# A change to a kernel

A Trainium2 kernel in Tile. Each change is traced through the code before it is run; then its result is given, and at the end why.

## The inputs

The reference program's inputs, by name, type and shape:

~~~text
x: float32 [1, 256, 256, 128]
L0_conv_mask: float32 [1, 256, 256]
L0_conv_ln_w: float32 [128]
L0_conv_ln_b: float32 [128]
L0_conv_w_tri: float32 [128, 4]
L0_conv_w_q: float32 [128, 128]
L0_conv_w_k: float32 [128, 128]
L0_conv_w_v: float32 [128, 128]
L0_conv_w_g: float32 [128, 128]
L0_conv_b_g: float32 [128]
L0_conv_w_o: float32 [128, 128]
L0_conv_b_o: float32 [128]
L1_conv_Wa1: float32 [128, 16]
L1_conv_ba1: float32 [16]
L1_conv_Wa2: float32 [128, 16]
L1_conv_ba2: float32 [16]
L1_conv_Wb1: float32 [128, 16]
L1_conv_bb1: float32 [16]
L1_conv_Wb2: float32 [128, 16]
L1_conv_bb2: float32 [16]
L1_conv_ln2_g: float32 [16]
L1_conv_ln2_b: float32 [16]
L1_conv_Wg: float32 [128, 128]
L1_conv_bg: float32 [128]
L1_conv_Wz: float32 [16, 128]
L1_conv_bz: float32 [128]
L2_conv_ln_in_w: float32 [128]
L2_conv_ln_in_b: float32 [128]
L2_conv_Wga: float32 [128, 128]
L2_conv_bga: float32 [128]
L2_conv_Wla: float32 [128, 128]
L2_conv_bla: float32 [128]
L2_conv_Wgb: float32 [128, 128]
L2_conv_bgb: float32 [128]
L2_conv_Wlb: float32 [128, 128]
L2_conv_blb: float32 [128]
L2_conv_ln_o_w: float32 [128]
L2_conv_ln_o_b: float32 [128]
L2_conv_Wgo: float32 [128, 128]
L2_conv_bgo: float32 [128]
L2_conv_Wlo: float32 [128, 128]
L2_conv_blo: float32 [128]
L3_conv_w1: float32 [1, 9, 128, 1]
L3_conv_b1: float32 [1]
L3_conv_w2: float32 [1, 9, 128, 128]
L3_conv_b2: float32 [128]
~~~

## The kernel

This version passes the check below. Parts that the changes do not touch are left out, as marked.

~~~python
from contextlib import ExitStack
from functools import partial
import concourse.bass as bass
import concourse.tile as tile
from concourse import mybir
from concourse.masks import make_identity
from concourse._compat import with_exitstack
F32 = mybir.dt.float32
AF = mybir.ActivationFunctionType
ALU = mybir.AluOpType
AX = mybir.AxisListType
DRAM = bass.MemoryType.DRAM
PSUM = bass.MemoryType.PSUM
P = 128
N = 256
D = 128
T = N * N
SC = 2048
NSC = T // SC
CK = 512
NH = 4
HC = 32
# ... lines 23 to 25 left out
TAPS = 9
@with_exitstack
def kernel_body(ctx: ExitStack, tc: tile.TileContext, a: dict, out: bass.AP):
# ... lines 29 to 31 left out
    dram = ctx.enter_context(tc.tile_pool(name="dram", bufs=1, space=DRAM))
    def rows(name, n):
        return dram.tile([n, T + PAD], F32, name=name)[:, 0:T]
    xT = rows("xT", D)
    triD = dram.tile([5, T], F32, name="triD")
    rsD = dram.tile([1, T], F32, name="rsD")
    mbD = dram.tile([N, N], F32, name="mbD")
    x1T = rows("x1T", D)
    abD = rows("abD", 32)
    znD = rows("znD", 16)
    x2T = rows("x2T", D)
    aD = dram.tile([P, D, 2 * N], F32, name="aD")
    bD = dram.tile([P, D, 2 * N], F32, name="bD")
    vrD = dram.tile([1, T], F32, name="vrD")
    rs2D = dram.tile([1, T], F32, name="rs2D")
    rkD = dram.tile([1, T], F32, name="rkD")
    kD = rows("kD", D)
    x3T = rows("x3T", D)
    NP = N + 8
# ... lines 51 to 55 left out
    eD = dram.tile([1, N * NP], F32, name="eD")
    const = ctx.enter_context(tc.tile_pool(name="const", bufs=1))
    ident = const.tile([P, P], F32, name="ident")
    make_identity(nc, ident)
    ones = const.tile([P, P], F32, name="ones")
# ... lines 61 to 75 stand in the diff
        nc.gpsimd.affine_select(
            out=gmat, in_=gmat, compare_op=ALU.is_ge, fill=0.0, base=base,
            pattern=[[-4 * sign, 32], [0, 4]], channel_multiplier=sign,
        )
    gmat = gmat.rearrange("p a b -> p (a b)")
    epst = const.tile([P, 1], F32, name="epst")
    nc.vector.memset(epst, EPS)
    def weight(name):
        src = a[name]
        t = const.tile([src.shape[0], src.shape[1]], F32, name=name + "_sb")
        nc.gpsimd.dma_start(t, src)
        return t
    def column(name):
        src = a[name]
        t = const.tile([src.shape[0], 1], F32, name=name + "_sb")
        nc.gpsimd.dma_start(t, src.unsqueeze(1))
# ... lines 92 to 96 left out
    for i, n in enumerate(("q", "k", "v", "g", "tri")):
# ... lines 98 to 102 left out
    for t, b, i in ((u1, ub1, "1"), (u2, ub2, "2")):
        for j, ab in enumerate("ab"):
            nc.gpsimd.dma_start(t[:, 16 * j : 16 * j + 16], a[f"L1_conv_W{ab}{i}"])
            for q in range(4):
                nc.gpsimd.dma_start(
                    b[32 * q + 16 * j : 32 * q + 16 * j + 16, :], a[f"L1_conv_b{ab}{i}"].unsqueeze(1)
                )
# ... lines 110 to 122 stand in the diff
    w2 = const.tile([P, 6, D], F32, name="w2")
    b2w = const.tile([P, 6], F32, name="b2w")
    for i, n in enumerate(W2):
        nc.gpsimd.dma_start(w2[:, i, :], a[f"L2_conv_W{n}"])
        nc.gpsimd.dma_start(b2w[:, i : i + 1], a[f"L2_conv_b{n}"].unsqueeze(1))
    sel = const.tile([P, 32], F32, name="sel")
    nc.vector.tensor_tensor(sel, ident[:, 0:32], ident[:, 32:64], ALU.add)
    nc.vector.tensor_tensor(sel, sel, ident[:, 64:96], ALU.add)
    nc.vector.tensor_tensor(sel, sel, ident[:, 96:128], ALU.add)
# ... lines 132 to 136 left out
    nc.gpsimd.dma_start(b1, a["L3_conv_b1"].unsqueeze(0).to_broadcast([P, 1]))
    w2c = const.tile([P, D], F32, name="w2c")
    nc.gpsimd.dma_start(w2c, a["L3_conv_w2"][0, 4])
    b2 = column("L3_conv_b2")
    fill = const.tile([TAPS, 2, 8], F32, name="fill")
    nc.vector.memset(fill[:, 0, :], 0.0)
# ... lines 143 to 150 stand in the diff
                nc.tensor.transpose(dst[:, u, t_ * P : (t_ + 1) * P], src[:, t_, u * P : (u + 1) * P], ident)
    def gn_part(stats, lo, hi, name):
        mv = const.tile([P, 2], F32, name=name)
        nc.vector.bn_aggr(mv, stats[:, lo:hi, :].rearrange("p n s -> p (n s)"))
        return mv
    def gn_merge(a, b, wa, name):
        mv = const.tile([P, 2], F32, name=name)
        d = const.tile([P, 2], F32, name=name + "_d")
        nc.vector.tensor_tensor(d[:, 0:1], a[:, 0:1], b[:, 0:1], ALU.subtract)
        nc.vector.scalar_tensor_tensor(mv[:, 0:1], d[:, 0:1], wa, b[:, 0:1], ALU.mult, ALU.add)
        nc.vector.scalar_tensor_tensor(d[:, 1:2], d[:, 0:1], wa * (1 - wa), d[:, 0:1], ALU.mult, ALU.mult)
# ... lines 162 to 171 stand in the diff
        ) as sb:
            pm = ps.tile([P, 1], F32, name=name + "_pm")
            nc.tensor.matmul(pm, lhsT=gmat, rhs=mv[:, 0:1], start=True, stop=True)
            mean = const.tile([P, 1], F32, name=name + "_mean")
            nc.vector.tensor_copy(mean, pm)
            d = sb.tile([P, 1], F32, name=name + "_d")
            nc.vector.tensor_sub(d, mv[:, 0:1], mean)
            nc.vector.scalar_tensor_tensor(d, d, d, mv[:, 1:2], ALU.mult, ALU.add)
            pv = ps.tile([P, 1], F32, name=name + "_pv")
            nc.tensor.matmul(pv, lhsT=gmat, rhs=d, start=True, stop=True)
            sd = sb.tile([P, 1], F32, name=name + "_sd")
            nc.scalar.activation(sd, pv, AF.Sqrt, bias=epst)
            rstd = const.tile([P, 1], F32, name=name + "_rstd")
            nc.vector.reciprocal(rstd, sd)
        return mean, rstd
    stats_pool = ctx.enter_context(tc.tile_pool(name="stats", bufs=2))
    def new_stats(name):
        return stats_pool.tile([P, T // CK, 6], F32, name=name, tag="gn_stats")
    stats0 = new_stats("stats0")
    layer0 = ExitStack()
    l0 = layer0.enter_context(tc.tile_pool(name="l0", bufs=1))
    mbT = l0.tile([P, 2, N], F32, name="mbT")
    wf = w0[:, : 4 * D]
    wt = l0.tile([P, 32], F32, name="wt")
    cqkg = l0.tile([P, 3], F32, name="cqkg")
# ... lines 197 to 203 stand in the diff
    RES = NSC // 2 + 2
    with tc.tile_pool(name="x0", bufs=1) as xres, tc.tile_pool(name="p0", bufs=3) as sb:
        held = {s: xres.tile([P, SC], F32, name=f"x0_{s}") for s in range(RES, NSC)}
        with tc.tile_pool(name="p0ps", bufs=3, space=PSUM) as ps, tc.tile_pool(
            name="f0ps", bufs=2, space=PSUM
        ) as fps, tc.tile_pool(name="f0", bufs=1) as wk, tc.manual_schedule():
            xts, loaded = {}, {}
            def load0(s):
                if s < NSC:
                    xts[s] = sb.tile([P, 2, 8, D], F32, name="p0_x", tag="xt")
                    nc.sync.dma_start(
                        xts[s], x_tok[s * SC : (s + 1) * SC, :].rearrange("(c p k) d -> p c k d", p=P, k=8)
                    )
            def folds():
                nc.vector.tensor_scalar(mk, mk, -1.0, INF, ALU.add, ALU.mult)
                nc.gpsimd.dma_start(mbD.rearrange("(t p) n -> p t n", p=P), mk)
                pt = fps.tile([P, 2, N], F32, name="f0_mk", tag="f0")
# ... lines 221 to 223 left out
                pq = fps.tile([P, 3], F32, name="f0_pq", tag="f0")
                for j, i in enumerate((0, 1, 3)):
# ... lines 226 to 234 left out
                pc = fps.tile([P, 4 * D], F32, name="f0_pc", tag="f0")
# ... lines 236 to 238 left out
                pc = fps.tile([P, NH], F32, name="f0_pc", tag="f0")
                nc.tensor.matmul(pc, lhsT=cen, rhs=w0[:, 4 * D :], start=True, stop=True)
                pv = fps.tile([P, D + NH], F32, name="f0_pv", tag="f0")
# ... lines 242 to 244 left out
                nc.vector.tensor_copy(cv, pv[:, :D].unsqueeze(1).to_broadcast([P, 4, D]))
                nc.vector.tensor_copy(ctri, pv[:, D:])
                pb = fps.tile([P, 1], F32, name="f1_z", tag="f0")
                nc.tensor.matmul(pb, lhsT=wz0, rhs=ln2b, start=True, stop=True)
# ... lines 249 to 258 stand in the diff
                        pb2[:, i : i + 1], lhsT=w2[:, i, :], rhs=lnib if i < 5 else lnob, start=True, stop=True
                    )
                yield
                nc.vector.tensor_tensor(b2w, b2w, pb2, ALU.add)
# ... lines 263 to 265 left out
                for lo, hi in ((0, 4), (4, 6)):
                    pc = fps.tile([P, (hi - lo) * D], F32, name="f0_pc2", tag="f0")
# ... lines 268 to 272 left out
                pb2 = fps.tile([P, TAPS + 1], F32, name="f0_ps", tag="f0")
# ... lines 274 to 279 left out
                nc.vector.scalar_tensor_tensor(kcol[:, 1:2], pk, -1.0, b2, ALU.mult, ALU.subtract)
# ... lines 281 to 286 left out
            for s in range(NSC):
                xt = xts.pop(s)
                xc = held[s] if s in held else sb.tile([P, SC], F32, name="p0_xc", tag="xs")
# ... lines 290 to 308 left out
                if s == NSC - 2:
                    mv_first = gn_part(stats0, 0, T // CK - 4, "gn0_a")
# ... lines 311 to 315 left out
        loaded = {s: loaded[s] for s in fresh}
        def fetch():
            if to_load:
                s = to_load.pop(0)
                loaded[s] = sb.tile([P, SC], F32, name="p1_xc", tag="xs")
# ... lines 321 to 325 left out
        for _ in range(5):
# ... lines 327 to 340 left out
        G = 4
# ... lines 342 to 355 left out
        with tc.tile_pool(name="p1", bufs=2) as wk_sb, tc.tile_pool(
            name="p1ps", bufs=4, space=PSUM
        ) as ps, tc.tile_pool(name="p1pe", bufs=1, space=PSUM) as psE:
            mw = wk_sb.tile([P, 32], F32, name="p1_mw", bufs=1)
            nc.vector.tensor_scalar(mw, wt, mneg, None, ALU.mult)
            pw = ps.tile([P, 32], F32, name="p1_pw", bufs=1)
# ... lines 362 to 364 left out
            with tc.manual_schedule():
                sums, late = [], []
                def store_pair(s, c, tr, queue):
                    queue.dma_start(triD[:, s * SC + c * CK : s * SC + (c + 1) * CK], tr[32 * c : 32 * c + 5, :])
                for i, s in enumerate(order):
                    xc = held[s] if s in held else loaded[s]
                    sq = sb.tile([P, SC], F32, name="p1_sq", tag="xt")
# ... lines 372 to 388 left out
                    for c in range(4):
                        store = partial(store_pair, s, c, tr)
                        if c == 3 or i == NSC - 2 and c == 2 or i == NSC - 1 and c > 0:
                            late.append(store)
                        else:
                            store(nc.gpsimd)
                    while len(sums) > (i < NSC - 1):
                        j, sq = sums.pop(0)
                        for c in range(4):
                            nc.tensor.matmul(
                                e2[32 * c : 32 * c + 32, :], lhsT=slide[:, 31 - j : 63 - j],
                                rhs=sq[:, c * CK : (c + 1) * CK], start=(j == order[0]), stop=(j == order[-1]),
# ... lines 401 to 406 left out
                nc.scalar.activation(rs0, rs0, AF.Square, bias=off[:, 4:5])
                nc.vector.tensor_tensor(rs0, e2, rs0, ALU.subtract)
                nc.vector.tensor_scalar(rs0, rs0, 0.0, None, ALU.max)
                nc.scalar.activation(rs0, rs0, AF.Sqrt, bias=epst)
                nc.vector.reciprocal(rs0, rs0)
    stats1 = new_stats("stats1")
    rzD = dram.tile([N // 4, 16, N], F32, name="rzD")
# ... lines 414 to 422 stand in the diff
        ) as psM, ExitStack() as by_hand:
            groups = {}
            rows = {}
            def load_x(g):
                x = sb.tile([P, GT], F32, name="p2_x", bufs=5)
                nc.sync.dma_start(x, xT[:, g * GT : (g + 1) * GT])
                groups[g] = dict(x=x)
            def load_rs(g):
                rs = sb.tile([P, GT], F32, name="p2_rs", bufs=1)
                nc.sync.dma_start(rs, rsD[:, g * GT : (g + 1) * GT].to_broadcast([P, GT]))
# ... lines 433 to 436 left out
            def centre(g):
                t = groups[g]
                t["xn"] = sb.tile([P, GT], F32, name="p2_xn")
                nc.scalar.activation(t["xn"], t["x"], AF.Identity, bias=mneg)
# ... lines 441 to 444 left out
            def tiles(g):
                t = groups[g]
                t["q"] = sb.tile([P, GT], F32, name="p2_q")
                t["k"] = sb.tile([P, GT], F32, name="p2_k")
                t["v"] = sb.tile([P, GT // P, D], F32, name="p2_v", bufs=3)
                t["g"] = sb.tile([P, GT], F32, name="p2_g", bufs=3)
                t["u"] = sb.tile([P, GT], F32, name="p2_u", bufs=3)
# ... lines 452 to 488 left out
            def bias(i, p):
# ... lines 490 to 494 left out
            def weigh(i):
                e, _ = rows[i]
# ... lines 497 to 501 left out
            def attend(i0):
                g, r0_ = divmod(i0, G)
                t = groups[g]
                t["o"] = psM.tile([P, 2, N], F32, name="p2_o", tag="p2_mm")
                for r in (r0_, r0_ + 1):
                    e, _ = rows[g * G + r]
                    for u in range(2):
                        for h in range(NH):
                            hp = slice(h * HC, (h + 1) * HC)
# ... lines 511 to 516 left out
                for r in (r0_, r0_ + 1):
                    _, es = rows.pop(g * G + r)
                    for h in range(NH):
                        hp = slice(h * HC, (h + 1) * HC)
                        nc.tensor.matmul(
                            t["z"][hp, :], lhsT=hot[:, r, :], rhs=es[:, h, :], start=(r == 0), stop=(r == G - 1)
                        )
            def gate(i0):
                g, r = divmod(i0, G)
                t = groups[g]
                rs_ = slice(r * N, (r + 2) * N)
                nc.vector.scalar_tensor_tensor(
                    t["u"][:, rs_], t["g"][:, rs_], 1.0, t["o"].rearrange("p r n -> p (r n)"), ALU.add, ALU.mult
                )
                if r == 0:
# ... lines 532 to 542 stand in the diff
                t["rb"] = rb
            def divide(g):
                t = groups[g]
                nc.gpsimd.tensor_tensor(t["u"], t["u"], t["rb"], ALU.mult)
            def output(g, c):
                t = groups[g]
                x1 = t["x"][:, c * CK : (c + 1) * CK]
                pd = psM.tile([P, CK], F32, name="p2_mm")
                nc.tensor.matmul(pd, lhsT=woh, rhs=t["u"][:, c * CK : (c + 1) * CK], start=True, stop=True)
                nc.vector.scalar_tensor_tensor(x1, pd, b_o, x1, ALU.add, ALU.add)
            def close(g, c):
# ... lines 554 to 560 stand in the diff
            tri = eb.tile([P, NH, 2, N], F32, name="tri", tag="p2_e")
            nc.sync.dma_start(
                tri.rearrange("p h t n -> p (h t) n"),
                triD[:NH, :].rearrange("h (t p n) -> p (h t) n", p=P, n=N),
# ... lines 565 to 571 left out
            rb = psS.tile([P, 2, CK], F32, name="p2i_rb", tag="p2_S")
            for c in range(2):
                nc.tensor.matmul(
                    rb[:, c, :], lhsT=sel[32 * c : 32 * c + 32, 0:1].to_broadcast([32, P]),
# ... lines 576 to 578 left out
            for w in range(2):
                for u in range(2):
                    nc.tensor.transpose(
                        pt[:, u, :].rearrange("p (s c w) -> p w c s", c=4, w=2)[:, w],
                        rs0[:, w * N + u * P : w * N + (u + 1) * P], ident,
                    )
            rsT = eb.tile([P, 2, N], F32, name="p2_rsT", tag="p2_es", bufs=5)
            nc.scalar.copy(rsT, pt)
            tiles(0)
            nc.vector.tensor_tensor(xn, xn, rb.rearrange("p c t -> p (c t)"), ALU.mult)
# ... lines 589 to 610 left out
            for j in range(2 * NG + 5):
                g, half = divmod(j, 2)
                now = j < 2 * NG
                back = 0 <= j - 2 < 2 * NG
                nxt = g + 1 if g + 1 < NG else None
# ... lines 616 to 634 left out
                if half == 1 and g + 2 < NG:
# ... lines 636 to 638 left out
                if now:
                    if j:
                        scores(2 * j)
                        bias(2 * j, 0)
                        bias(2 * j, 1)
# ... lines 644 to 649 left out
                if now:
                    weigh(2 * j)
                    scores(2 * j + 1)
                    bias(2 * j + 1, 0)
                if nxt:
                    project(nxt, "q", half)
                if out:
                    output(*out)
                if now:
                    bias(2 * j + 1, 1)
                if nxt:
                    project(nxt, "k", half)
                    project(nxt, "v", half)
                    project(nxt, "g", half)
                if out:
# ... lines 665 to 678 stand in the diff
        nc.vector.tensor_scalar(bad, pn, P - 0.5, None, ALU.is_lt)
        nc.vector.tensor_tensor(flag, bad[:, 0:1], bad[:, 1:2], ALU.max)
    again = nc.values_load(flag[0:1, 0:1], min_val=0, max_val=1)
    with tc.If(again > 0):
        general_attention(
            tc, dict(xT=xT, rsD=rsD, mbD=mbD, triD=triD, x1T=x1T),
# ... lines 685 to 692 stand in the diff
    vb2 = const.tile([P, 1], F32, name="vb2")
    wgf = const.tile([P, D], F32, name="wgf")
    bgf = const.tile([P, 1], F32, name="bgf")
    with tc.tile_pool(name="f1ps", bufs=1, space=PSUM) as ps:
        for w, wf_, ub, vb, n in ((u1, v1, ub1, vb1, "1"), (u2, v2, ub2, vb2, "2")):
            nc.vector.tensor_scalar(wf_, w, r1, None, ALU.mult)
            pb = ps.tile([P, 1], F32, name="f1_u" + n)
            for q in range(4):
                nc.tensor.matmul(pb[32 * q : 32 * q + 32, :], lhsT=wf_, rhs=m1, start=True, stop=True)
            nc.vector.tensor_tensor(vb, ub, pb, ALU.subtract)
        nc.vector.tensor_scalar(wgf, wg1, r1, None, ALU.mult)
# ... lines 704 to 836 stand in the diff
    nc.vector.tensor_scalar(slide2, slide, r2, None, ALU.mult)
    m2neg = const.tile([P, 1], F32, name="m2neg")
    nc.vector.tensor_scalar(m2neg, m2, -1.0, None, ALU.mult)
    mr2neg = const.tile([P, 1], F32, name="mr2neg")
    nc.vector.tensor_tensor(mr2neg, m2neg, r2, ALU.mult)
    off2 = const.tile([P, 1], F32, name="off2")
    with tc.tile_pool(name="f2", bufs=1) as sb, tc.tile_pool(name="f2ps", bufs=1, space=PSUM) as ps:
        po = ps.tile([P, 1], F32, name="f2_o")
# ... lines 845 to 847 left out
    def broadcast_rows(psX, rows, s, name, tag="x"):
        rb = [psX.tile([P, 2, CK], F32, name=name, tag=tag) for _ in range(2)]
        for c in range(4):
            nc.tensor.matmul(
                rb[c // 2][:, c % 2, :], lhsT=sel[32 * c : 32 * c + 32, s : s + 1].to_broadcast([32, P]),
                rhs=rows[32 * c : 32 * c + 32, :], start=True, stop=True,
            )
        return [t.rearrange("p c t -> p (c t)") for t in rb]
    rs2_scope = ExitStack()
    rs2_pool = rs2_scope.enter_context(tc.tile_pool(name="rs2", bufs=1))
    gates = {s: rs2_pool.tile([P, SC], F32, name=f"gate_{s}") for s in (NSC - 2, NSC - 1)}
    KB = 4
    BT = KB * SC
    with tc.tile_pool(name="p5", bufs=2) as sb, tc.tile_pool(name="p5psX", bufs=1, space=PSUM) as psX, tc.tile_pool(
        name="p5psM", bufs=3, space=PSUM
    ) as psM, tc.manual_schedule():
        xs, sqs, zns, vars_ = {}, {}, {}, {}
        def load5(s):
            if s < NSC:
                xs[s] = sb.tile([P, SC], F32, name="p5_x", bufs=7)
# ... lines 868 to 909 left out
        def spread5(s):
            if s < NSC:
                zns[s] = sb.tile([P, SC], F32, name="p5_zn", bufs=3)
# ... lines 913 to 934 left out
        zns[0] = sb.tile([P, SC], F32, name="p5_zn", bufs=3)
        for h, rb in enumerate(broadcast_rows(psM, var, 0, "p5_pm", tag="p5_pm")):
            hs = slice(h * H2, (h + 1) * H2)
            nc.vector.scalar_tensor_tensor(zns[0][:, hs], xs[0][:, hs], m2, rb, ALU.subtract, ALU.mult)
        del xs[0]
        for s in range(NSC):
            b, j = divmod(s, KB)
            load5(s + 7)
            ab = [sb.tile([P, SC], F32, name=n) for n in ("p5_a", "p5_b")]
            if j < 2:
                square5((b + 1) * KB + 2 * j)
            for h in range(2):
                hs = slice(h * H2, (h + 1) * H2)
                for i in range(2):
                    pg = product5(s, 2 * i, h)
# ... lines 950 to 979 left out
    z7_pool = rs2_scope.enter_context(tc.tile_pool(name="z7", bufs=2))
# ... lines 981 to 993 left out
    with tc.tile_pool(name="p6", bufs=3) as sb, tc.tile_pool(name="p6ps", bufs=3, space=PSUM) as ps:
        nc.vector.memset(k1, 0.0)
        nc.gpsimd.memset(k2, 0.0)
        with tc.manual_schedule():
            quads = {}
            def load6(q):
                if q < D // 4:
                    A = sb.tile([P, 4, 2 * N], F32, name="p6_A")
                    nc.sync.dma_start(A, aD[:, 4 * q : 4 * q + 4, :])
                    B = sb.tile([P, 4, 2 * N], F32, name="p6_B")
# ... lines 1004 to 1009 left out
            at = turn6(0)
            for c in range(D):
# ... lines 1012 to 1014 left out
                nxt = turn6(c + 1) if c + 1 < D else None
                pz = tri_multiply(nc, ps, at, quads[q][1], c % 4).rearrange("p t n -> p (t n)")
                at = nxt
                nc.scalar.copy(K[:, c % 4, :], pz)
                sq = sb.tile([P, 2 * N], F32, name="p6_sq")
# ... lines 1020 to 1030 left out
    with tc.tile_pool(name="p7", bufs=2) as sb, tc.tile_pool(name="p7psX", bufs=2, space=PSUM) as psX, tc.tile_pool(
        name="p7psM", bufs=2, space=PSUM
    ) as psM, tc.manual_schedule():
        ks, zns, gts = {}, {}, dict(gates)
# ... lines 1035 to 1039 left out
        def normalise_k(s):
            if s < NSC:
                rb = broadcast_rows(psX, rk, s, "p7_rk")
                for h in range(2):
                    hs = slice(h * H2, (h + 1) * H2)
                    nc.vector.tensor_tensor(ks[s][:, hs], rb[h], ks[s][:, hs], ALU.mult)
        def normalise_z(s):
            if s < NSC and s not in gates:
                rb = broadcast_rows(psX, rs2, s, "p7_rz")
                zns[s] = z7_pool.tile([P, SC], F32, name="p7_zn")
                for h in range(2):
                    hs = slice(h * H2, (h + 1) * H2)
# ... lines 1052 to 1060 left out
        def gate7(s, h):
            if s < NSC and s not in gates:
                if h == 0:
                    gts[s] = sb.tile([P, SC], F32, name="p7_g", bufs=5)
# ... lines 1065 to 1080 left out
        nc.scalar.activation(k2, k2, AF.Sqrt, bias=epst, scale=1.0 / D)
# ... lines 1082 to 1098 left out
        for s in range(NSC):
# ... lines 1100 to 1102 left out
            for h in range(2):
                hs = slice(h * H2, (h + 1) * H2)
# ... lines 1105 to 1136 left out
    with tc.tile_pool(name="f3ps", bufs=1, space=PSUM) as ps:
# ... lines 1138 to 1142 left out
    R = 8
# ... lines 1144 to 1147 left out
    BW = NP // 8
    LEAD = 6
    with tc.tile_pool(name="p9", bufs=2) as sb, tc.tile_pool(name="p9psM", bufs=2, space=PSUM) as psM, tc.tile_pool(
        name="p9psX", bufs=2, space=PSUM
    ) as psX, tc.manual_schedule():
        x3r = x3T.rearrange("d (h w) -> d h w", w=N)
        xs, zs, pbs, qs, blocks = {}, {}, {}, {}, {}
# ... lines 1155 to 1175 left out
        def load_taps(St, row, up, width, at, lo=0):
# ... lines 1177 to 1378 left out
def general_attention(tc, d, w, dram, stats1):
    nc = tc.nc
    G = 4
    GT = G * N
    qscale = 1.0 / float(HC) ** 0.5
    statD = dram.tile([N // G, P, 12], F32, name="statD")
    with tc.tile_pool(name="gac", bufs=1) as cs, tc.tile_pool(name="ga", bufs=1) as sb, tc.tile_pool(
        name="gae", bufs=2
    ) as eb, tc.tile_pool(name="gaS", bufs=2, space=PSUM) as psS, tc.tile_pool(
        name="gaT", bufs=2, space=PSUM
    ) as psT, tc.tile_pool(name="gaM", bufs=2, space=PSUM) as psM:
# ... lines 1390 to 1493 left out
def tri_turn(nc, ps, sb, A, c, ident, evacuate):
    Ac = A[:, c, :].rearrange("p (t k u) -> p t u k", t=2, u=2)
    pa = ps.tile([P, 2, N], F32, name="tp_a")
    for u in range(2):
        for t in range(2):
            nc.tensor.transpose(pa[:, u, t * P : (t + 1) * P], Ac[:, t, u, :], ident)
    at = sb.tile([P, 2, N], F32, name="tp_at")
    evacuate(at, pa)
    return at
def tri_multiply(nc, ps, at, B, c):
    Bc = B[:, c, :].rearrange("p (u n) -> p u n", u=2)
    pz = ps.tile([P, 2, N], F32, name="tp_z")
    for t in range(2):
        for u in range(2):
            nc.tensor.matmul(
                pz[:, t, :], lhsT=at[:, u, t * P : (t + 1) * P], rhs=Bc[:, u, :], start=(u == 0), stop=(u == 1)
            )
    return pz
# ... lines 1512 to 1521 left out
def kernel(**inputs):
# ... lines 1523 to 1536 left out
    for i, (shape, dtype) in enumerate(_OUTS):
        dt = _mybir.dt.from_np(_np.dtype(dtype))
        outs.append(nc.dram_tensor(f"out_{i}_dram", shape, dt, kind="ExternalOutput").ap())
# ... lines 1540 to 1543 left out
~~~

## The check

Each version is built for the chip and then run in the instruction-level simulator with its race detector on. The run must end, and the outputs must be finite and agree with the reference within bounds. A version can fail by a data race, a semaphore race, a deadlock, NaN or inf, wrong values, a read of memory that it has not written, or a refusal by the build. The simulator fills memory that was never written with NaN and refuses most reads of bytes that still belong to an earlier tile. Tile gives a tile its slot at its first write; tiles of one tag take their slots in the order in which the code first writes them, while other ready work may be reordered; a deadlock over slots is found when the kernel is built.

## Change 1, to the kernel above

~~~diff
--- before.py
+++ after.py
@@ -61,15 +61,15 @@
     nc.gpsimd.memset(ones, 1.0)
     cen = const.tile([P, P], F32, name="f0_c")
     nc.vector.tensor_scalar(cen, ident, -1.0 / D, None, ALU.add)
-    cen4 = const.tile([P, 4, 32], F32, name="f1_c")
-    nc.vector.memset(cen4, -1.0 / 16)
-    for q in range(4):
-        for sign, base in ((1, -32 * q), (-1, 32 * q + 31)):
-            nc.gpsimd.affine_select(
-                out=cen4[:, q, :], in_=cen4[:, q, :], compare_op=ALU.is_ge, fill=0.0, base=base,
-                pattern=[[0, 32]], channel_multiplier=sign,
-            )
-    nc.vector.tensor_tensor(cen4.rearrange("p q c -> p (q c)"), cen4.rearrange("p q c -> p (q c)"), ident, ALU.add)
+    cen16 = const.tile([P, 8, 16], F32, name="f1_c")
+    nc.gpsimd.memset(cen16, -1.0 / 16)
+    for sign, base in ((1, 0), (-1, 15)):
+        nc.gpsimd.affine_select(
+            out=cen16, in_=cen16, compare_op=ALU.is_ge, fill=0.0, base=base,
+            pattern=[[-16 * sign, 8], [0, 16]], channel_multiplier=sign,
+        )
+    cen16 = cen16.rearrange("p q c -> p (q c)")
+    nc.vector.tensor_tensor(cen16, cen16, ident, ALU.add)
     gmat = const.tile([P, 32, 4], F32, name="gmat")
     nc.gpsimd.memset(gmat, 0.25)
     for sign, base in ((1, 0), (-1, 3)):
@@ -110,13 +110,12 @@
     wg1, bg1 = weight("L1_conv_Wg"), column("L1_conv_bg")
     wz0, bz0 = weight("L1_conv_Wz"), column("L1_conv_bz")
     ln2b = column("L1_conv_ln2_b")
-    wz4 = const.tile([P, D], F32, name="wz4")
+    wz4 = const.tile([P, 2, D], F32, name="wz4")
     nc.vector.memset(wz4, 0.0)
     g4 = const.tile([P, 1], F32, name="g4")
-    nc.vector.memset(g4, 0.0)
-    for q in range(4):
-        nc.gpsimd.dma_start(wz4[32 * q : 32 * q + 16, :], a["L1_conv_Wz"])
-        nc.gpsimd.dma_start(g4[32 * q : 32 * q + 16, :], a["L1_conv_ln2_g"].unsqueeze(1))
+    for q in range(8):
+        nc.gpsimd.dma_start(wz4[16 * q : 16 * q + 16, q % 2, :], a["L1_conv_Wz"])
+        nc.gpsimd.dma_start(g4[16 * q : 16 * q + 16, :], a["L1_conv_ln2_g"].unsqueeze(1))
     lniw, lnib = column("L2_conv_ln_in_w"), column("L2_conv_ln_in_b")
     lnow, lnob = column("L2_conv_ln_o_w"), column("L2_conv_ln_o_b")
     W2 = ("ga", "la", "gb", "lb", "go", "lo")
@@ -143,8 +142,6 @@
     nc.vector.memset(fill[:, 1, :], -1e30)
     wsum = const.tile([P, TAPS], F32, name="wsum")
     kcol = const.tile([P, 3], F32, name="kcol")
-    def store_groups(queue, dst, s, src):
-        queue.dma_start(dst[:, s * SC : (s + 1) * SC].rearrange("c (q t) -> q c t", q=4), src)
     def turn(dst, src):
         for u in range(2):
             for t_ in range(2):
@@ -162,10 +159,6 @@
         nc.vector.scalar_tensor_tensor(d[:, 1:2], a[:, 1:2], wa, d[:, 1:2], ALU.mult, ALU.add)
         nc.vector.scalar_tensor_tensor(mv[:, 1:2], b[:, 1:2], 1 - wa, d[:, 1:2], ALU.mult, ALU.add)
         return mv
-    def gn_finish(stats, name):
-        mv = const.tile([P, 2], F32, name=name + "_mv")
-        nc.vector.bn_aggr(mv, stats.rearrange("p n s -> p (n s)"))
-        return gn_groups(mv, name)
     def gn_groups(mv, name):
         with tc.tile_pool(name=name + "_ps", bufs=1, space=PSUM) as ps, tc.tile_pool(
             name=name + "_sb", bufs=1
@@ -197,7 +190,6 @@
     cv = l0.tile([P, 4, D], F32, name="cv")
     ctri = l0.tile([P, NH], F32, name="ctri")
     bz = const.tile([P, 1], F32, name="bz")
-    wzc = const.tile([P, D], F32, name="wzc")
     slide = const.tile([P, 63], F32, name="slide")
     nc.vector.memset(slide, 0.0)
     nc.vector.memset(slide[:, 31:32], 1.0 / D)
@@ -249,10 +241,10 @@
                 nc.vector.tensor_scalar(wz4, wz4, g4, None, ALU.mult)
                 yield
                 nc.vector.tensor_add(bz, pb, bz0)
-                pw = fps.tile([P, D], F32, name="f1_w", tag="f0")
-                nc.tensor.matmul(pw, lhsT=cen4.rearrange("p q c -> p (q c)"), rhs=wz4, start=True, stop=True)
+                pw = fps.tile([P, 2, D], F32, name="f1_w", tag="f0")
+                nc.tensor.matmul(pw, lhsT=cen16, rhs=wz4, start=True, stop=True)
                 yield
-                nc.vector.tensor_copy(wzc, pw)
+                nc.vector.tensor_copy(wz4, pw)
                 pb2 = fps.tile([P, 6], F32, name="f0_pb2", tag="f0")
                 for i in range(6):
                     nc.tensor.matmul(
@@ -414,9 +406,9 @@
     NG = N // G
     GT = G * N
     qscale = 1.0 / float(HC) ** 0.5
-    with tc.tile_pool(name="p2c", bufs=1) as cs:
+    with tc.tile_pool(name="p2e", bufs=6) as eb, tc.tile_pool(name="p2c", bufs=1) as cs:
         triT = cs.tile([P, NH, 2, N], F32, name="triT")
-        with tc.tile_pool(name="p2", bufs=2) as sb, tc.tile_pool(name="p2e", bufs=6) as eb, tc.tile_pool(
+        with tc.tile_pool(name="p2", bufs=2) as sb, tc.tile_pool(
             name="p2S", bufs=2, space=PSUM
         ) as psS, tc.tile_pool(name="p2z", bufs=1, space=PSUM) as psZ, tc.tile_pool(
             name="p2M", bufs=3, space=PSUM
@@ -532,11 +524,12 @@
                     return
                 rz = sb.tile([P, N], F32, name="p2_rz")
                 nc.vector.reciprocal(rz, t["z"])
+                queue = nc.sync if g < NG - 1 else nc.scalar
                 for h in range(NH):
-                    nc.sync.dma_start(rzD[g, h * G : (h + 1) * G, :], rz[h * HC : h * HC + G, :])
+                    queue.dma_start(rzD[g, h * G : (h + 1) * G, :], rz[h * HC : h * HC + G, :])
                 rb = sb.tile([P, GT], F32, name="p2_rb")
                 for h in range(NH):
-                    nc.sync.dma_start(
+                    queue.dma_start(
                         rb[h * HC : (h + 1) * HC, :],
                         rzD[g, h * G : (h + 1) * G, :].rearrange("r n -> (r n)").unsqueeze(0).to_broadcast([HC, GT]),
                     )
@@ -554,7 +547,8 @@
                 x1 = groups[g]["x"]
                 nc.vector.bn_stats(stats1[:, g * 2 + c, :], x1[:, c * CK : (c + 1) * CK])
                 if c == 1:
-                    nc.sync.dma_start(x1T[:, g * GT : (g + 1) * GT], x1)
+                    queue = nc.sync if g < NG - 2 else nc.scalar
+                    queue.dma_start(x1T[:, g * GT : (g + 1) * GT], x1)
                     del groups[g]
             by_hand.enter_context(tc.manual_schedule())
             load_x(0)
@@ -665,14 +659,26 @@
                     close(*out)
                 if half == 0 and 0 <= g - 2 < NG:
                     divide(g - 2)
+                if j == 2 * NG + 2:
+                    mv_first = gn_part(stats1, 0, 2 * NG - 2, "gn1_a")
                 if half == 1 and g + 2 < NG:
                     prepare(g + 2)
+    order1 = [b + h * NSC // 2 for b in range(NSC // 2) for h in range(2)]
+    KEEP, MORE, FIRST = 10, 5, 8
+    x1_scope = ExitStack()
+    x1_pool = x1_scope.enter_context(tc.tile_pool(name="x1", bufs=KEEP))
+    xs = {}
+    def load1(i, pool):
+        s = order1[i]
+        xs[s] = pool.tile([P, SC], F32, name=f"x1_{s}", tag="x1")
+        nc.sync.dma_start(xs[s], x1T[:, s * SC : (s + 1) * SC])
+    for i in range(FIRST):
+        load1(i, x1_pool)
+    mv1 = gn_merge(mv_first, gn_part(stats1, 2 * NG - 2, 2 * NG, "gn1_b"), 1.0 - 1.0 / NG, "gn1_mv")
     flag = const.tile([P, 1], mybir.dt.int32, name="flag")
     with tc.tile_pool(name="chk", bufs=1) as sb, tc.tile_pool(name="chkps", bufs=1, space=PSUM) as ps:
-        mv = sb.tile([P, 2], F32, name="chk_mv")
-        nc.vector.bn_aggr(mv, stats1.rearrange("p n s -> p (n s)"))
         ok = sb.tile([P, 2], F32, name="chk_ok")
-        nc.vector.tensor_scalar(ok, mv, 0.0, 0.0, ALU.mult, ALU.is_equal)
+        nc.vector.tensor_scalar(ok, mv1, 0.0, 0.0, ALU.mult, ALU.is_equal)
         pn = ps.tile([P, 2], F32, name="chk_n")
         nc.tensor.matmul(pn, lhsT=ones, rhs=ok, start=True, stop=True)
         bad = sb.tile([P, 2], F32, name="chk_bad")
@@ -685,8 +691,10 @@
             dict(wf=wf, wo=wo, b_g=b_g, b_o=b_o, cqkg=cqkg, cv=cv, ctri=ctri, toff=toff, mneg=mneg, ident=ident),
             dram, stats1,
         )
-    layer0.close()
-    m1, r1 = gn_finish(stats1, "gn1")
+        nc.vector.bn_aggr(mv1, stats1.rearrange("p n s -> p (n s)"))
+        for s in order1[:FIRST]:
+            nc.sync.dma_start(xs[s], x1T[:, s * SC : (s + 1) * SC])
+    m1, r1 = gn_groups(mv1, "gn1")
     v1 = const.tile([P, 32], F32, name="v1")
     v2 = const.tile([P, 32], F32, name="v2")
     vb1 = const.tile([P, 1], F32, name="vb1")
@@ -704,133 +712,213 @@
         pb = ps.tile([P, 1], F32, name="f1_g")
         nc.tensor.matmul(pb, lhsT=wgf, rhs=m1, start=True, stop=True)
         nc.vector.tensor_tensor(bgf, bg1, pb, ALU.subtract)
-    stats2 = new_stats("stats2")
-    R1 = 8
-    with tc.tile_pool(name="x1", bufs=1) as xres, tc.tile_pool(name="xs1", bufs=3) as xsb:
-        held = {s: xres.tile([P, SC], F32, name=f"x1_{s}") for s in range(0, NSC, NSC // R1)}
-        with tc.tile_pool(name="p3", bufs=3) as sb, tc.tile_pool(name="p3ps", bufs=3, space=PSUM) as ps:
-            for s in range(NSC):
-                ss = slice(s * SC, (s + 1) * SC)
-                xt = held[s] if s in held else xsb.tile([P, SC], F32, name="p3_x", tag="xs")
-                nc.sync.dma_start(xt, x1T[:, ss])
+    c1neg = const.tile([P, 1], F32, name="c1neg")
+    nc.vector.tensor_scalar(c1neg, mv1[:, 0:1], -1.0, None, ALU.mult)
+    usum = const.tile([P, 2 * NSC], F32, name="usum")
+    qsum = const.tile([P, NSC], F32, name="qsum")
+    with x1_scope, tc.tile_pool(name="xs1", bufs=MORE) as xs_pool:
+        with tc.tile_pool(name="p3", bufs=3) as sb, tc.tile_pool(
+            name="p3ps", bufs=3, space=PSUM
+        ) as ps, tc.manual_schedule():
+            halves, done = [], []
+            def close3():
+                s, s1 = halves.pop(0)
+                ab = sb.tile([P, CK], F32, name="p3_ab", bufs=5)
+                nc.scalar.activation(ab, s1, AF.Sigmoid)
+                done.append((s, ab))
+            def store3():
+                s, ab = done.pop(0)
+                for q in range(4):
+                    (nc.gpsimd if q < 2 else nc.sync).dma_start(
+                        abD.rearrange("c (q s t) -> q s c t", q=4, t=CK)[q, s], ab[32 * q : 32 * q + 32, :]
+                    )
+            for i in range(FIRST, KEEP + MORE):
+                load1(i, x1_pool if i < KEEP else xs_pool)
+            for i, s in enumerate(order1):
                 p1 = ps.tile([P, CK], F32, name="p3_1")
                 p2 = ps.tile([P, CK], F32, name="p3_2")
                 for pp, w in ((p1, v1), (p2, v2)):
                     for c in range(4):
                         nc.tensor.matmul(
-                            pp[32 * c : 32 * c + 32, :], lhsT=w, rhs=xt[:, c * CK : (c + 1) * CK],
+                            pp[32 * c : 32 * c + 32, :], lhsT=w, rhs=xs[s][:, c * CK : (c + 1) * CK],
                             start=True, stop=True,
                         )
+                if i >= KEEP and i + MORE < NSC:
+                    load1(i + MORE, xs_pool)
+                if len(done) > 1:
+                    store3()
                 s1 = sb.tile([P, CK], F32, name="p3_s1")
                 nc.scalar.activation(s1, p1, AF.Identity, bias=vb1)
                 nc.vector.scalar_tensor_tensor(s1, p2, vb2, s1, ALU.add, ALU.mult)
-                ab = sb.tile([P, CK], F32, name="p3_ab", bufs=10)
-                nc.scalar.activation(ab, s1, AF.Sigmoid)
-                store_groups(nc.gpsimd, abD, s, ab)
-        loaded = {}
-        def fetch1(pool, tag, bufs):
-            for s in range(NSC):
-                if s not in held and s not in loaded:
-                    loaded[s] = pool.tile([P, SC], F32, name="p4_x", tag=tag, bufs=bufs)
-                    nc.sync.dma_start(loaded[s], x1T[:, s * SC : (s + 1) * SC])
-                    return
-        with tc.tile_pool(name="z", bufs=1) as zb, tc.tile_pool(name="zs", bufs=2) as sb, tc.tile_pool(
-            name="zps", bufs=2, space=PSUM
-        ) as ps:
-            Z = zb.tile([P, 16, 2 * N], F32, name="Z")
-            s1 = zb.tile([P, 2 * N], F32, name="z_s1")
-            s2 = zb.tile([P, 2 * N], F32, name="z_s2")
-            base = zb.tile([P, 2 * N], F32, name="z_base")
-            for q in range(4):
-                A = sb.tile([P, 4, 2 * N], F32, name="z_A")
-                nc.sync.dma_start(A, abD[4 * q : 4 * q + 4, :].rearrange("c (p t) -> p c t", p=P))
-                B = sb.tile([P, 4, 2 * N], F32, name="z_B")
-                nc.sync.dma_start(B, abD[16 + 4 * q : 20 + 4 * q, :].rearrange("c (p t) -> p c t", p=P))
-                for c in range(4):
-                    at = tri_turn(nc, ps, sb, A, c, ident, nc.scalar.copy)
-                    pz = tri_multiply(nc, ps, at, B, c).rearrange("p t n -> p (t n)")
-                    k = 4 * q + c
+                halves.append((s, s1))
+                if i:
+                    close3()
+            close3()
+            while done:
+                store3()
+        with tc.tile_pool(name="zc", bufs=1) as zc:
+            s1 = zc.tile([P, 2 * N], F32, name="z_s1")
+            spread = zc.tile([P, 16, 32], F32, name="spread")
+            for h in range(2):
+                nc.gpsimd.tensor_copy(
+                    spread[:, :, 16 * h : 16 * h + 16],
+                    sel[:, 16 * h : 16 * h + 16].unsqueeze(2).to_broadcast([P, 16, 16]),
+                )
+            with tc.tile_pool(name="z", bufs=2) as sb, tc.tile_pool(
+                name="zps", bufs=3, space=PSUM
+            ) as ps, tc.manual_schedule():
+                s2 = sb.tile([P, 2 * N], F32, name="z_s2", bufs=1)
+                base = sb.tile([P, 2 * N], F32, name="z_base", bufs=1)
+                AB, stores = {}, []
+                def load_z(g):
+                    if g < 8:
+                        AB[g] = [sb.tile([P, 2, 2 * N], F32, name=n, bufs=3) for n in ("z_A", "z_B")]
+                        A, B = AB[g]
+                        nc.sync.dma_start(A, abD[2 * g : 2 * g + 2, :].rearrange("c (p t) -> p c t", p=P))
+                        for c in range(2):
+                            nc.sync.dma_start(
+                                B[:, c, :], abD[16 + 2 * g + c, :].rearrange("(q s t) -> s q t", q=4, t=CK)
+                            )
+                def turn_z(k):
+                    if k < 16:
+                        return tri_turn(nc, ps, sb, AB[k // 2][0], k % 2, ident, nc.scalar.copy)
+                for g in range(3):
+                    load_z(g)
+                at = turn_z(0)
+                for k in range(16):
+                    if k and k % 2 == 0:
+                        load_z(k // 2 + 2)
+                    nxt = turn_z(k + 1)
+                    pz = tri_multiply(nc, ps, at, AB[k // 2][1], k % 2).rearrange("p t n -> p (t n)")
+                    at = nxt
+                    Z = sb.tile([P, 2 * N], F32, name="z_z", bufs=4)
                     if k == 0:
                         nc.vector.tensor_copy(base, pz)
-                        nc.vector.memset(Z[:, 0, :], 0.0)
-                        continue
-                    nc.vector.tensor_tensor(Z[:, k, :], pz, base, ALU.subtract)
-                    sq = sb.tile([P, 2 * N], F32, name="z_sq", bufs=3)
-                    nc.scalar.activation(sq, Z[:, k, :], AF.Square)
-                    if k == 1:
-                        nc.gpsimd.tensor_copy(s1, Z[:, k, :])
-                        nc.gpsimd.tensor_copy(s2, sq)
+                        nc.vector.memset(Z, 0.0)
                     else:
-                        nc.gpsimd.tensor_tensor(s1, s1, Z[:, k, :], ALU.add)
-                        nc.gpsimd.tensor_tensor(s2, s2, sq, ALU.add)
-            for i in range(3):
-                fetch1(xsb, "xs", 3)
-            nc.vector.scalar_tensor_tensor(s1, s1, -1.0 / 16, s1, ALU.mult, ALU.mult)
-            nc.vector.tensor_tensor(s2, s2, s1, ALU.add)
-            nc.vector.tensor_scalar(s2, s2, 0.0, None, ALU.max)
-            nc.scalar.activation(s2, s2, AF.Sqrt, bias=epst, scale=1.0 / 16)
-            nc.vector.reciprocal(s1, s2)
-            for q in range(4):
-                zq = Z[:, 4 * q : 4 * q + 4, :]
-                nc.vector.tensor_tensor(zq, zq, s1.unsqueeze(1).to_broadcast([P, 4, 2 * N]), ALU.mult)
-                nc.sync.dma_start(
-                    znD[4 * q : 4 * q + 4, :].rearrange("c (p t) -> p c t", p=P),
-                    zq,
-                )
-        with tc.tile_pool(name="p4", bufs=2) as sb, tc.tile_pool(name="p4psg", bufs=2, space=PSUM) as psg, tc.tile_pool(
-            name="p4psz", bufs=2, space=PSUM
-        ) as psz, tc.manual_schedule():
-            zns = {}
-            def fetch_zn(b):
-                zns[b] = sb.tile([P, 4, CK], F32, name="p4_zn", bufs=3)
-                for c in range(4):
-                    nc.sync.dma_start(
-                        zns[b][32 * c : 32 * c + 16, :, :],
-                        znD[:, b * 4 * SC : (b + 1) * 4 * SC].rearrange("k (s c t) -> c k s t", c=4, t=CK)[c],
+                        nc.vector.tensor_tensor(Z, pz, base, ALU.subtract)
+                        sq = s2 if k == 1 else sb.tile([P, 2 * N], F32, name="z_sq", bufs=3)
+                        nc.scalar.activation(sq, Z, AF.Square)
+                        if k == 1:
+                            nc.vector.tensor_copy(s1, Z)
+                        else:
+                            nc.vector.tensor_tensor(s1, s1, Z, ALU.add)
+                            (nc.vector if k == 15 else nc.gpsimd).tensor_tensor(s2, s2, sq, ALU.add)
+                    stores.append((k, Z))
+                    if len(stores) > 1 or k == 15:
+                        for k_, Z_ in stores if k == 15 else stores[:1]:
+                            nc.sync.dma_start(znD[k_].rearrange("(p t) -> p t", p=P), Z_)
+                        stores = stores[1:]
+                    if k % 2 == 1 and KEEP + k // 2 < KEEP + MORE:
+                        load1(KEEP + k // 2, xs_pool)
+                nc.vector.scalar_tensor_tensor(s1, s1, -1.0 / 16, s1, ALU.mult, ALU.mult)
+                nc.vector.tensor_tensor(s2, s2, s1, ALU.add)
+                nc.vector.tensor_scalar(s2, s2, 0.0, None, ALU.max)
+                nc.scalar.activation(s2, s2, AF.Sqrt, bias=epst, scale=1.0 / 16)
+                nc.vector.reciprocal(s1, s2)
+            with tc.tile_pool(name="p4", bufs=3) as sb, tc.tile_pool(
+                name="p4psg", bufs=2, space=PSUM
+            ) as psg, tc.tile_pool(name="p4psz", bufs=2, space=PSUM) as psz, tc.manual_schedule():
+                zs, gts, sums = {}, {}, []
+                junk = sb.tile([P, SC], F32, name="p4_junk", bufs=1)
+                by_dve = (5, 11, 17, 23, 29, NSC - 1)
+                def fetch_z(i):
+                    if i < NSC:
+                        zs[i] = sb.tile([P, 2, CK], F32, name="p4_z")
+                        for m in range(2):
+                            nc.sync.dma_start(
+                                zs[i][:, m, :],
+                                znD.rearrange("k (j b t) -> b j k t", j=8, t=CK)[order1[i] + m],
+                            )
+                def scale_z(i):
+                    if i < NSC:
+                        rb = psg.tile([P, 2, CK], F32, name="p4_rb", tag="p4_pg")
+                        for m in range(2):
+                            for c in range(4):
+                                q = slice(32 * c, 32 * c + 32)
+                                nc.tensor.matmul(
+                                    rb[q, m, :], lhsT=spread[q, order1[i] + m, :], rhs=s1[q, :], start=True, stop=True
+                                )
+                        nc.vector.tensor_tensor(zs[i], zs[i], rb, ALU.mult)
+                def gate4(i):
+                    if i < NSC:
+                        xt = xs[order1[i]]
+                        gts[i] = sb.tile([P, SC], F32, name="p4_g", bufs=4)
+                        for h in range(2):
+                            pg = psg.tile([P, 2, CK], F32, name="p4_pg")
+                            for c in range(2):
+                                k = 2 * h + c
+                                nc.tensor.matmul(
+                                    pg[:, c, :], lhsT=wgf, rhs=xt[:, k * CK : (k + 1) * CK], start=True, stop=True
+                                )
+                            nc.scalar.activation(
+                                gts[i][:, h * 2 * CK : (h + 1) * 2 * CK], pg.rearrange("p c t -> p (c t)"),
+                                AF.Sigmoid, bias=bgf,
+                            )
+                def sum4():
+                    i = sums.pop(0)
+                    nc.scalar.activation(
+                        junk, xs[order1[i]], AF.Square, bias=c1neg, accum_out=qsum[:, i : i + 1]
                     )
-            def finish(s, x2):
-                for c in range(4):
-                    nc.vector.bn_stats(stats2[:, s * 4 + c, :], x2[:, c * CK : (c + 1) * CK])
-                nc.sync.dma_start(x2T[:, s * SC : (s + 1) * SC], x2)
-            pending = []
-            for b in range(2):
-                fetch_zn(b)
-            for _ in range(4):
-                fetch1(sb, "xs2", 4)
-            for s in range(NSC):
-                if s % 4 == 1 and s // 4 + 2 < NSC // 4:
-                    fetch_zn(s // 4 + 2)
-                xt = held[s] if s in held else loaded[s]
-                gt = sb.tile([P, SC], F32, name="p4_g", bufs=3)
-                for h in range(2):
-                    pg = psg.tile([P, 2, CK], F32, name="p4_pg")
-                    for c in range(2):
-                        k = 2 * h + c
+                LEAD = 2
+                fetch_z(0)
+                fetch_z(4)
+                for i in range(LEAD + 1):
+                    gate4(i)
+                scale_z(0)
+                for i, s in enumerate(order1):
+                    xt = xs[s]
+                    if i:
+                        gate4(i + LEAD)
+                    if i % 4 == 0:
+                        fetch_z(i + 8)
+                    if i % 4 == 2:
+                        scale_z(i + 2)
+                    half, z = i % 2, zs[i - i % 4]
+                    pz = [psz.tile([P, 2, CK], F32, name="p4_pz") for _ in range(2)]
+                    for c in range(4):
+                        q = slice(32 * c, 32 * c + 32)
                         nc.tensor.matmul(
-                            pg[:, c, :], lhsT=wgf, rhs=xt[:, k * CK : (k + 1) * CK], start=True, stop=True
+                            pz[c // 2][:, c % 2, :], lhsT=wz4[q, half, :], rhs=z[q, (i // 2) % 2, :],
+                            start=True, stop=True,
                         )
-                    nc.scalar.activation(
-                        gt[:, h * 2 * CK : (h + 1) * 2 * CK], pg.rearrange("p c t -> p (c t)"), AF.Sigmoid, bias=bgf
-                    )
-                pz = [psz.tile([P, 2, CK], F32, name="p4_pz") for _ in range(2)]
-                for c in range(4):
-                    nc.tensor.matmul(
-                        pz[c // 2][:, c % 2, :], lhsT=wzc[32 * c : 32 * c + 16, :],
-                        rhs=zns[s // 4][32 * c : 32 * c + 16, s % 4, :], start=True, stop=True,
-                    )
-                for h in range(2):
-                    gh = gt[:, h * 2 * CK : (h + 1) * 2 * CK]
-                    nc.vector.scalar_tensor_tensor(
-                        gh, pz[h].rearrange("p c t -> p (c t)"), bz, gh, ALU.add, ALU.mult
-                    )
-                nc.gpsimd.tensor_tensor(xt, xt, gt, ALU.add)
-                pending.append((s, xt))
-                if len(pending) > 1:
-                    finish(*pending.pop(0))
-                    if s > 1 and s - 2 not in held:
-                        fetch1(*((xsb, "xs", 3) if len(loaded) % 7 < 3 else (sb, "xs2", 4)))
-            finish(*pending.pop(0))
-    m2, r2 = gn_finish(stats2, "gn2")
+                    gt = gts.pop(i)
+                    for h in range(2):
+                        hs = slice(h * 2 * CK, (h + 1) * 2 * CK)
+                        pzh = pz[h].rearrange("p c t -> p (c t)")
+                        nc.vector.scalar_tensor_tensor(
+                            pzh if i in by_dve else gt[:, hs], pzh, bz, gt[:, hs], ALU.add, ALU.mult,
+                            accum_out=usum[:, 2 * i + h : 2 * i + h + 1],
+                        )
+                    if i in by_dve:
+                        for h in range(2):
+                            hs = slice(h * 2 * CK, (h + 1) * 2 * CK)
+                            nc.vector.tensor_tensor(
+                                xt[:, hs], pz[h].rearrange("p c t -> p (c t)"), xt[:, hs], ALU.add
+                            )
+                    else:
+                        nc.gpsimd.tensor_tensor(xt, xt, gt, ALU.add)
+                    sums.append(i)
+                    if len(sums) > 1:
+                        sum4()
+                    if i:
+                        s_ = order1[i - 1]
+                        nc.sync.dma_start(x2T[:, s_ * SC : (s_ + 1) * SC], xs[s_])
+                    j = i - 3 + KEEP + MORE
+                    if i > 2 and j < NSC:
+                        load1(j, x1_pool if j % (KEEP + MORE) < KEEP else xs_pool)
+                sum4()
+                nc.sync.dma_start(x2T[:, s * SC : (s + 1) * SC], xt)
+    layer0.close()
+    mv2 = const.tile([P, 2], F32, name="gn2_mv")
+    d2 = const.tile([P, 2], F32, name="gn2_d2")
+    nc.vector.tensor_reduce(d2[:, 0:1], usum, AX.X, ALU.add)
+    nc.vector.tensor_scalar(d2[:, 0:1], d2[:, 0:1], 1.0 / T, None, ALU.mult)
+    nc.vector.tensor_reduce(d2[:, 1:2], qsum, AX.X, ALU.add)
+    nc.vector.tensor_tensor(mv2[:, 0:1], mv1[:, 0:1], d2[:, 0:1], ALU.add)
+    nc.vector.tensor_tensor(mv2[:, 1:2], d2[:, 0:1], d2[:, 0:1], ALU.mult)
+    nc.vector.scalar_tensor_tensor(mv2[:, 1:2], d2[:, 1:2], 1.0 / T, mv2[:, 1:2], ALU.mult, ALU.subtract)
+    m2, r2 = gn_groups(mv2, "gn2")
     wf2 = const.tile([P, 5, D], F32, name="wf2")
     nc.vector.tensor_scalar(wf2, w2[:, 0:5, :], r2, None, ALU.mult)
     slide2 = const.tile([P, 63], F32, name="slide2")
~~~

### Trace

1. Inventory, in diff order.
 - `cen4` [P,4,32] becomes `cen16` [P,8,16], in 16-blocks.
 - `wz4` becomes [P,2,D] and `g4` loses its memset.
 - `store_groups`, `gn_finish` and `wzc` go; the centred weight is copied back into `wz4`.
 - Pool `p2e` opens before `p2c`; the last rz and x1T DMAs move to `nc.scalar`.
 - `mv_first`, `order1`, pool `x1` (10 slots of 8 KiB) and eight early loads are added; the NaN check uses `mv1`.
 - The If branch redoes `mv1` and those loads; `layer0.close()` moves later.
 - Phases p3, z and p4 are rewritten with a permuted `abD`/`znD`; statistics come from `usum` and `qsum`.

2. `cen16`: with sign 1 the condition is p-16q >= 0, with sign -1 it is 15-p+16q >= 0, so p lies in [16q,16q+15]. Adding `ident` gives I - 1/16 per block. `wz4[16 * q : 16 * q + 16, q % 2, :]`: rows 32c..+15 hold Wz in plane 0, rows 32c+16..+31 in plane 1, and the memset zeroes the rest. Eight DMAs of 16 rows write all of `g4`, so dropping its memset leaves nothing unwritten.

3. `pw` [P,2,D] is 256 fp32, half a bank. The matmul reads `wz4`, then `tensor_copy(wz4, pw)` overwrites it; the copy depends on `pw`, so it follows the read. The zeros stay zero, since centring never leaves a 16-block.

4. Is `mv_first` too early? NG is 64, so it covers stats 0..125 at j=130. `divide(g - 2)` sits at j=2g+4 counted from the group, and the loop has 133 trips. If `out` follows at 2g+5 and 2g+6, group 62 closes at j=130, in the call just above the new line, and group 63 at 131 and 132. The assignment of `out` is left out; the trip count fits only this spacing. The merge weight 1-1/64 equals 126/128.

5. Pool order: `x1` opens after p2e, p2c and p2 have closed; chk, gn1 and f1ps nest above it; `with x1_scope` closes it before `layer0.close()`. This is last-in first-out. In the If, `general_attention` now runs beside 80 KiB more; its tiles are left out, so no total forms.

6. Permutation. `b + h * NSC // 2` gives 0,16,1,17,..., so order1[i] = i//2 + 16(i%2). `store3` puts token 2048s+512q+t at column 16384q+512s+t. `z_A` partition 32q+s holds image rows 8s+2q and the next. `z_B` reads "s q t", so partition 4s+q holds rows 2(4s+q) and the next, which is what `tri_multiply` sums over. The result Z at partition 32q+s carries the permutation of A, and `znD[k]` has the same columns as `abD`. The DMA from [32,4,512] to [128,512] has differing shapes with equal element order. The removed `store_groups` likewise joined a [4,32,512] view with a [128,512] tile and built. The leading partition dim of the tile is not re-stepped in the code.

7. `fetch_z`: view "k (j b t) -> b j k t" with j=8, b=16. Column block j=2q+h, b is s=b+16h, so partition 32q+16h+k holds channel k of that s. For i=0 b is 0,1; i=4, 2,3; i=28, 14,15. In the product, `half` = i%2 selects the plane with Wz in rows 16h..., and `(i // 2) % 2` selects m. At i=6: s=3, zs[4], m=1, b=3: right. At i=31: s=31, zs[28], m=1, h=1: right.

8. `spread[32q+r, b, 16h+k]` = sel[., 16h+b], one when r=16h+b. Thus `rb` at 32q+16h+k is the reciprocal from `s1` at partition 32q+16h+b, which is the tile s=b+16h. Correct, and all four quadrants and both m are written before the multiply.

9. Question: these matmuls use row tile 32c and output quadrant 32c, and four of them share bank m. The Trainium skill's PSUM page measures a collision for different row tiles in one bank and quadrant; here each has its own quadrant. The page also quotes AWS's wider warning that different row tiles may not access one bank at once. So the measured case is avoided, and the wider wording is not excluded by any line. This remains the riskiest point.

10. Slots in p3. Orders 0..9 sit in `x1`, 10..14 in `xs1`. At i=10, after its matmuls, `load1(15, xs_pool)` takes order 10's slot; the last is at i=26. `done` holds back stores by at most two with `p3_ab` at 5. `close3` pops only the preceding trip, so `p3_s1` at 3 suffices.

11. Slots in z. At k=2 group 3 takes group 0's slot: `turn_z(0)`, `turn_z(1)` and both multiplies are already issued. At k=10 group 7 takes group 4's; at 12 and 14 nothing. `tp_at` has 2: turn(k+1) follows multiply(k-1). Orders 10..14 are reloaded at k=1,3,5,7,9. `z_sq` starts at k=2; at k=1 the square goes straight into `s2`, so `s1` and `s2` are written before their sums. At k=15 both waiting Z tiles are stored.

12. Slots in p4. At i=3, j=15 goes to `x1`, slot of order 0, whose store and `sum4` were issued at i=1. At i=13, j=25 takes order 10's slot in `xs1`. At i=18 and 19, j=30 and 31 take the slots of 15 and 16, used up by trip 17 and 18: order 15's store and sum came at i=16, order 16's at i=17. `fetch_z(12)` at i=4 takes z0, last read at i=3. Gates 0..2 precede the loop, then i+2 each trip, with four slots. Every slot wait points back in the code, which leaves no cycle.

13. PSUM in p4: `p4_pg` and `p4_rb` share a tag, 2 slots of 2 banks, plus `p4_pz` 2 of 2: eight banks. zps has six, p3ps six. SBUF in p4: 80+40+4+52 KiB, plus const, l0 and stats, several of whose tiles are left out.

14. Operands: the `by_dve` form writes fp32 into PSUM and reads one PSUM tensor; the later add also has one. GpSimd sees only SBUF tiles. The gate reads `xs` two trips before the add overwrites it.

15. Statistics: x2=x1+u. `usum`/T is the shift d; `qsum` sums (x2-mean1)^2, so var = qsum/T - d^2, as `mv2` is formed. Columns 0..63 and 0..31 are all written, the last by the trailing `sum4()`. That the `accum_out` of `scalar_tensor_tensor` adds along the free dim is what the code relies on; the Trainium skill names an accumulator output without stating its operation there.

16. Weighing. Indexing, slots, banks and the statistics algebra close on printed lines. The riskiest new access is `rb[q, m, :]` by four row tiles; `q = slice(32 * c, 32 * c + 32)` on the output closes the measured collision by separate quadrants. Space beside `x1` and the accumulator's operation are smaller doubts. The forecast is a pass.

Verdict before the run: it passes the check (chance of passing: 70 in 100).

### Result

The version passed the check. It also gave the right result on a Trainium2 chip.

## Why change 1 passed

A near version deadlocked:

~~~text
DeadlockException: Deadlock detected!
Tile x1_30_15779 (needed by I-15780, InstDMACopy from kernel.py::676) is waiting for a slot of tag 'x1' of pool 'xs1' (bufs=5); all of that tag's slots are held by x1_21_15655, x1_22_15730, x1_23_15753, x1_28_15681, x1_29_15703.
Tile p4_pz_15966 (needed by I-15968, InstMatmult from kernel.py::883) is waiting for a slot of tag 'p4_pz' (without tag= or offset=, a tile's tag is its name) of pool 'p4psz' (bufs=2); all of that tag's slots are held by p4_pz_15946, p4_pz_15947.
If the tiles on a line above must be live at the same time, raise bufs= for their tag or give some of them another tag.
  line 1630, in kernel: with _tile.TileContext(nc) as tc:
~~~

From that version to this one (the hunks that bear on the fault; 5 others are left out):

~~~diff
--- before.py
+++ after.py
@@ -664,7 +664,5 @@
                 if half == 1 and g + 2 < NG:
                     prepare(g + 2)
-    order1 = [
-        2 * b + h for b0 in range(NSC // 2) if b0 % 8 < 4 for b in (b0, b0 + 4) for h in range(2)
-    ]
+    order1 = [b + h * NSC // 2 for b in range(NSC // 2) for h in range(2)]
     KEEP, MORE, FIRST = 10, 5, 8
     x1_scope = ExitStack()
@@ -909,5 +907,5 @@
                     j = i - 3 + KEEP + MORE
                     if i > 2 and j < NSC:
-                        load1(j, x1_pool if j < 2 * KEEP + MORE else xs_pool)
+                        load1(j, x1_pool if j % (KEEP + MORE) < KEEP else xs_pool)
                 sum4()
                 nc.sync.dma_start(x2T[:, s * SC : (s + 1) * SC], xt)
~~~

The easiest place to break is the slot that the last two x1 loads take. `j = i - 3 + KEEP + MORE` issues j=30 at i=18 and j=31 at i=19. The near version chose `x1_pool if j < 2 * KEEP + MORE else xs_pool`, so orders 25 to 31 all went to `xs1`, which has five slots. Under its `order1`, the holders x1_21, x1_28, x1_29, x1_22 and x1_23 are orders 25 to 29, and x1_30 is order 30. The load at i=18 therefore needed order 25's slot. That tile's square and its x2T store come at trip 26, and the store stands behind the waiting load on `nc.sync` under `tc.manual_schedule()`. The `p4_pz` line is likely a consequence; the message does not give its chain.

The passing line, `j % (KEEP + MORE) < KEEP`, sends 30 and 31 to `x1`. They take the slots of orders 15 and 16, whose stores and squares were issued at i=16 and i=17. Orders 15 to 29 get the same pool in both versions.

The rule comes from the code and the message: a slot must be released by work that neither depends on the load that wants it nor stands behind that load on the same queue under `tc.manual_schedule()`. The layout rewrite differs too, but the message names slots only. Restoring the old pool choice alone: not run.

The trace in hindsight. Step 12 decided it: orders 30 and 31 in `x1` take the slots of 15 and 16, already used, and its counts hold. Step 16 ranked the row tiles above this, though the neighbour failed on the slot.

Step 14, "two trips before the add", is false for orders 0 and 1: gates 0 to 2 precede the loop, so order 0's gate comes just before trip 0 and order 1's one trip ahead of its own.

Step 4 rested on left-out assignments of `out`; steps 5 and 13 left space sums open. The pass settles those for this build, and the accumulator's sum in step 15. The chip result supports step 9's separate quadrants in this kernel, without refuting the wider AWS wording.

To carry over. When loads are handed to two fixed-size pools in rotation, run the pool choice to the last index and check that each slot's previous tile has its final use issued before the load, above all where a later store sits behind that load on the same queue.
